# A change to a kernel

A Trainium2 kernel in Tile. Each change is traced through the code before it is run; then its result is given, and at the end why.

## The inputs

From the reference program:

~~~python
kernel_name = 'mk_gnn_ffn_d4_gnn_r8_32a928'
~~~

The reference program's inputs, by name, type and shape:

~~~text
x: float32 [256, 768]
src: int32 [4096]
dst: int32 [4096]
edge_type_3: int32 [4096]
L0_gnn_query_embs: float32 [8, 64, 768]
L0_gnn_W_rel1: float32 [3, 768, 768]
L0_gnn_W_root1: float32 [768, 768]
L0_gnn_b1: float32 [768]
L0_gnn_W_rel2: float32 [3, 768, 768]
L0_gnn_W_root2: float32 [768, 768]
L0_gnn_b2: float32 [768]
L0_gnn_Wg: float32 [768, 1536]
L0_gnn_bg: float32 [768]
L0_gnn_Wq: float32 [768, 1536]
L0_gnn_bq: float32 [768]
L0_ffn_g1: float32 [768]
L0_ffn_b1: float32 [768]
L0_ffn_g2: float32 [768]
L0_ffn_b2: float32 [768]
L0_ffn_Wr: float32 [768]
L0_ffn_br: float32 []
L0_ffn_Wq: float32 [768, 768]
L0_ffn_bq: float32 [768]
L0_ffn_Wk: float32 [768, 768]
L0_ffn_bk: float32 [768]
L0_ffn_Wv: float32 [768, 768]
L0_ffn_bv: float32 [768]
L0_ffn_Wo: float32 [768, 768]
L0_ffn_bo: float32 [768]
L0_ffn_Wm: float32 [768, 768]
L0_ffn_bm: float32 [768]
L0_ffn_W1: float32 [768, 384]
L0_ffn_bf1: float32 [384]
L0_ffn_W2: float32 [384, 768]
L0_ffn_bf2: float32 [768]
L1_gnn_W1: float32 [768, 1024]
L1_gnn_a_src1: float32 [4, 256]
L1_gnn_a_dst1: float32 [4, 256]
L1_gnn_b1: float32 [1024]
L1_gnn_g1: float32 [1024]
L1_gnn_be1: float32 [1024]
L1_gnn_Wr1: float32 [768, 1024]
L1_gnn_br1: float32 [1024]
L1_gnn_W2: float32 [1024, 768]
L1_gnn_a_src2: float32 [1, 768]
L1_gnn_a_dst2: float32 [1, 768]
L1_gnn_b2: float32 [768]
L1_gnn_g2: float32 [768]
L1_gnn_be2: float32 [768]
L1_gnn_Wr2: float32 [1024, 768]
L1_gnn_br2: float32 [768]
L1_ffn_Wr: float32 [8, 768]
L1_ffn_Wi: float32 [8, 384, 768]
L1_ffn_bi: float32 [8, 384]
L1_ffn_Wo: float32 [8, 768, 384]
L1_ffn_bo: float32 [8, 768]
L2_gnn_W1: float32 [1024, 768]
L2_gnn_att_src1: float32 [8, 128]
L2_gnn_att_dst1: float32 [8, 128]
L2_gnn_b1: float32 [1024]
L2_gnn_W2: float32 [768, 1024]
L2_gnn_att_src2: float32 [1, 768]
L2_gnn_att_dst2: float32 [1, 768]
L2_gnn_b2: float32 [768]
L2_ffn_gate_w: float32 [8, 768]
L2_ffn_gate_b: float32 [8]
L2_ffn_W1: float32 [8, 768, 768]
L2_ffn_B1: float32 [8, 768]
L2_ffn_W3: float32 [8, 768, 768]
L2_ffn_B3: float32 [8, 768]
L2_ffn_W2: float32 [8, 384, 768]
L2_ffn_B2: float32 [8, 768]
L2_ffn_Ws1: float32 [768, 768]
L2_ffn_Bs1: float32 [768]
L2_ffn_Ws3: float32 [768, 768]
L2_ffn_Bs3: float32 [768]
L2_ffn_Ws2: float32 [384, 768]
L2_ffn_Bs2: float32 [768]
L3_gnn_W: float32 [64, 64]
L3_gnn_attn_l: float32 [1, 12, 64]
L3_gnn_attn_r: float32 [1, 12, 64]
L3_gnn_W_res: float32 [64, 64]
L3_ffn_W_qkv: float32 [2304, 768]
L3_ffn_b_qkv: float32 [2304]
L3_ffn_W_gate: float32 [8, 768]
L3_ffn_b_gate: float32 [8]
L3_ffn_A: float32 [8, 16, 768]
L3_ffn_B_lora: float32 [8, 2304, 16]
L3_ffn_W_proj: float32 [768, 768]
L3_ffn_b_proj: float32 [768]
~~~

## The kernel

This version passes the check below. Parts that the changes do not touch are left out, as marked.

~~~python
from contextlib import ExitStack
import concourse.bass as bass
import concourse.tile as tile
from concourse import mybir
from concourse._compat import with_exitstack
from concourse.masks import make_identity
F32 = mybir.dt.float32
BF16 = mybir.dt.bfloat16
F16 = mybir.dt.float16
I32 = mybir.dt.int32
AF = mybir.ActivationFunctionType
OP = mybir.AluOpType
AX = mybir.AxisListType
P = 128
N = 256
NC = 2
D = 768
KD = D // P
NE = 4096
NREL = 3
NB, LQ = 8, 64
# ... lines 22 to 25 left out
COLS = [
    ("L0_gnn_b1", 6), ("L0_gnn_b2", 6), ("L0_gnn_bq", 6),
# ... lines 28 to 32 left out
COL_AT = {}
NCOL = 0
for _n, _c in COLS:
    COL_AT[_n] = NCOL
    NCOL += _c
SMALL = [("L0_ffn_br", 1), ("L2_ffn_gate_b", 8), ("L3_ffn_b_gate", 8)]
SMALL_AT = {}
NSMALL = 0
for _n, _c in SMALL:
    SMALL_AT[_n] = NSMALL
    NSMALL += _c
@with_exitstack
def graph_ffn_stack_kernel(ctx: ExitStack, tc: tile.TileContext, a: dict, out: bass.AP):
    nc = tc.nc
    const = ctx.enter_context(tc.tile_pool(name="const", bufs=1))
    small = ctx.enter_context(tc.tile_pool(name="small", bufs=2))
# ... lines 49 to 63 stand in the diff
        return small.tile(shape, dtype, tag=name, name=name, bufs=bufs)
    def load_w(src, name):
        K, M = src.shape
        kc = K // P
        view = src.rearrange("(c p) n -> p c n", p=P)
        if kc * M <= KD * D:
            t = wpool.tile([P, kc, M], F32, tag="w", name=name)
            nc.sync.dma_start(t, view)
            return lambda k, lo, hi: t[:, k, lo:hi]
        if kc > KD:
            h = kc // 2
            ts = []
            for i in range(2):
                t = wpool.tile([P, h, M], F32, tag="w", name=f"{name}_{i}")
                nc.sync.dma_start(t, view[:, i * h:(i + 1) * h, :])
                ts.append(t)
# ... lines 80 to 82 left out
        for i in range(2):
            t = wpool.tile([P, kc, h], F32, tag="w", name=f"{name}_{i}")
            nc.sync.dma_start(t, view[:, :, i * h:(i + 1) * h])
            ts.append(t)
        return lambda k, lo, hi: ts[lo // h][:, k, lo - (lo // h) * h:hi - (lo // h) * h]
    def mm_t(ps, w, lo, xT, kcs, start=True, stop=True):
        for k in range(kcs):
            nc.tensor.matmul(ps, w(k, lo, lo + P), xT[:, k, :], start=start and k == 0, stop=stop and k == kcs - 1)
    def mm_n(acc, w, xT, kcs, c, m, stop=True):
        h = m // 2
        for i in range(2):
            for k in range(kcs):
                nc.tensor.matmul(acc[:, i, :h], xT[:, k, c * P:(c + 1) * P], w(k, i * h, (i + 1) * h),
                                 start=k == 0, stop=stop and k == kcs - 1)
# ... lines 97 to 106 stand in the diff
    nc.gpsimd.dma_start(smalls, a["smalls"].partition_broadcast(P))
    def col(name, i):
        at = COL_AT[name] + i
        return cols[:, at:at + 1]
    qcols = const.tile([P, 2, KD], F32, name="qcols")
    for i, n in enumerate(("L0_ffn_bq", "L3_ffn_b_qkv")):
# ... lines 113 to 122 stand in the diff
        nch = 2
        w = d // nch
        stats = st([P, NC, nch, 6], "ln_stats")
        mv = st([P, NC, 2], "ln_mv")
        rs = st([P, NC], "ln_rs")
        for c in range(NC):
            for j in range(nch):
                nc.vector.bn_stats(stats[:, c, j, :], src[:, c, j * w:(j + 1) * w])
            nc.vector.bn_aggr(mv[:, c, :], stats[:, c, :, :])
        nc.scalar.activation(rs, mv[:, :, 1], AF.Sqrt, bias=eps_t)
        nc.vector.reciprocal(rs, rs)
        for c in range(NC):
            nc.vector.tensor_scalar(dst[:, c, :], src[:, c, :], mv[:, c, 0:1], rs[:, c:c + 1],
                                    op0=OP.subtract, op1=OP.mult)
            if g is not None:
                nc.vector.tensor_tensor(dst[:, c, :], dst[:, c, :], g, OP.mult)
                nc.vector.tensor_tensor(dst[:, c, :], dst[:, c, :], b, OP.add)
    def to_t(src, dst, kcs):
        for k in range(0, kcs, 2):
            ps = bank("ps_tr").rearrange("p (k n) -> p k n", k=2)
            for j in range(2):
                for c in range(NC):
                    nc.tensor.transpose(ps[:, j, c * P:(c + 1) * P], src[:, c, (k + j) * P:(k + j + 1) * P], ident)
            nc.scalar.copy(dst[:, k:k + 2, :], ps)
    def row_bcast(dst, col_of, n):
        for i in range(0, n, 2):
            w = min(2, n - i)
            ps = bank("ps_row").rearrange("p (k n) -> p k n", k=2)
            for j in range(w):
                for c in range(NC):
                    nc.tensor.matmul(ps[:, j, c * P:(c + 1) * P], col_of(c, i + j).to_broadcast([P, P]), ident,
                                     start=True, stop=True)
            nc.scalar.copy(dst[:, i:i + w, :], ps[:, :w, :])
    def rank_mask(v, n, k, name):
# ... lines 157 to 160 left out
        nc.vector.tensor_tensor(gt, other, own, OP.is_gt)
        nc.vector.tensor_tensor(eq, other, own, OP.is_equal)
        nc.vector.tensor_tensor(eq, eq, tri[:, None, :n, :n].to_broadcast([P, NC, n, n]), OP.mult)
# ... lines 164 to 169 left out
    def softmax8(v):
        m = st([P, NC], "sm_m")
        nc.vector.tensor_reduce(m, v, AX.X, OP.max)
        nc.vector.tensor_tensor(v, v, m[:, :, None].to_broadcast([P, NC, 8]), OP.subtract)
        nc.scalar.activation(v, v, AF.Exp)
    def normalize8(v):
# ... lines 176 to 178 left out
        nc.vector.tensor_tensor(v, v, s[:, :, None].to_broadcast([P, NC, 8]), OP.mult)
    def router(xT, wr):
        wrt = st([P, KD, 8], "router_w")
        nc.sync.dma_start(wrt, wr.rearrange("(c p) e -> p c e", p=P))
        ps = bank("ps_router")
# ... lines 184 to 190 left out
    def attention(pool, qT, kT, v, ctxT):
        def weigh(hp):
            acc = acc2("lg_acc")
            lg = acc.rearrange("p j (c n) -> p j c n", c=NC)
            for c in range(NC):
                for j in range(2):
                    r = slice(j * 64, (j + 1) * 64)
                    nc.tensor.matmul(lg[:, j, c, :], qT[r, hp, c * P:(c + 1) * P], kT[r, hp, :], start=True, stop=True)
            m = st([P, 2, NC], "at_m", bufs=3)
            nc.vector.tensor_reduce(m, lg, AX.X, OP.max, negate=True)
            pr = pool.tile([P, 2, NC, N], F32, tag="at_p", name="at_p", bufs=3)
            s = st([P, 2, NC], "at_s", bufs=3)
            for j in range(2):
                for c in range(NC):
                    nc.scalar.activation(pr[:, j, c, :], lg[:, j, c, :], AF.Exp, bias=m[:, j, c:c + 1],
                                         accum_out=s[:, j, c:c + 1])
            nc.vector.reciprocal(s, s)
            for j in range(2):
                for c in range(NC):
                    nc.vector.tensor_scalar(pr[:, j, c, :], pr[:, j, c, :], s[:, j, c:c + 1], None, op0=OP.mult)
            return pr
        def mix(hp, pr):
            pt = pool.tile([P, 2, NC, N], F32, tag="at_pt", name="at_pt", bufs=2)
            for j in range(2):
                ps = bank("ps_pt").rearrange("p (k n) -> p k n", k=NC)
                for k in range(NC):
                    for c in range(NC):
                        nc.tensor.transpose(ps[:, k, c * P:(c + 1) * P], pr[:, j, c, k * P:(k + 1) * P], ident)
                (nc.vector.tensor_copy if j == 0 else nc.scalar.copy)(pt[:, j, :, :], ps)
            ps = bank("ps_ctx")[:, :N]
            for k in range(NC):
                for j in range(2):
                    h = 2 * hp + j
                    nc.tensor.matmul(ps[j * 64:(j + 1) * 64, :], v[:, k, h * 64:(h + 1) * 64], pt[:, j, k, :],
                                     start=k == 0, stop=k == NC - 1)
            nc.scalar.copy(ctxT[:, hp, :], ps)
        ahead = [weigh(0), weigh(1)]
        for hp in range(KD):
            mix(hp, ahead.pop(0))
            if hp + 2 < KD:
                ahead.append(weigh(hp + 2))
    def gat(pool, xl, H, C, asrc, adst, cnt, neg, clamp, post):
        hc = H * C
        a2 = st([P, 2, NC, H], f"gat_a{H}")
        for w, row in enumerate((asrc, adst)):
            for c in range(NC):
                tmp = pool.tile([P, hc], F32, tag="gat_tmp", name="gat_tmp")
                nc.vector.tensor_tensor(tmp, xl[:, c, :], row, OP.mult)
# ... lines 239 to 241 left out
        for d in range(NC):
# ... lines 243 to 246 left out
            nc.vector.scalar_tensor_tensor(ef, zf, 0.2, zf, op0=OP.mult, op1=OP.max)
# ... lines 248 to 250 left out
            nc.vector.tensor_tensor(e, e, m[:, :, None].to_broadcast([P, H, N]), OP.subtract)
            nc.scalar.activation(e, e, AF.Exp)
            nc.vector.tensor_tensor(e, e, cnt[:, d, None, :].to_broadcast([P, H, N]), OP.mult)
# ... lines 254 to 258 left out
            for h in range(0, H, 2):
                w = min(2, H - h)
                ps = bank("ps_pt").rearrange("p (h s n) -> p h s n", h=2, s=NC)
                for j in range(w):
                    for s in range(NC):
                        nc.tensor.transpose(ps[:, j, s, :], e[:, h + j, s * P:(s + 1) * P], ident)
                nc.scalar.copy(pt[:, h:h + w, :, :], ps[:, :w, :, :])
            acc = acc2("gat_acc")
# ... lines 267 to 272 left out
                        nc.tensor.matmul(acc[:, i, lo - i * half:lo - i * half + w], pt[:, h, s, :],
                                         xl[:, s, lo:lo + w], start=s == 0, stop=s == NC - 1)
            post(d, acc, rs)
    def scaled(dst, acc, rs, H, C):
        half = H * C // 2
        if H == 1:
            nc.vector.tensor_scalar(halves(dst), acc[:, :, :half], rs, None, op0=OP.mult)
            return
        h2 = H // 2
        for i in range(2):
            nc.vector.tensor_tensor(
                dst[:, i * half:(i + 1) * half].rearrange("p (h c) -> p h c", h=h2),
                acc[:, i, :half].rearrange("p (h c) -> p h c", h=h2),
# ... lines 286 to 296 stand in the diff
        def feature_tile(name):
            return g0t.tile([P, KD, N], F32, tag="t", name=name)
        xn = wtile("xn", (NC, D))
# ... lines 300 to 310 stand in the diff
        qT = g0.tile([P, KD, NB * LQ], F32, name="qT")
        nc.sync.dma_start(qT, a["L0_gnn_qT"].rearrange("(c p) n -> p c n", p=P))
        bg = g0.tile([P, KD], F32, name="bg")
        nc.gpsimd.dma_start(bg, a["L0_gnn_bg"].rearrange("(c p) -> p c", p=P))
        w_gb = load_w(a["L0_gnn_WgBT"], "w_gb")
        w_ga = load_w(a["L0_gnn_WgAT"], "w_ga")
        zs = [wtile("z", (NC, D)) for _ in range(NREL)]
        pieces = [(r, c, i) for r in range(NREL) for c in range(NC) for i in range(2)]
# ... lines 319 to 324 stand in the diff
            nc.vector.scalar_tensor_tensor(key, idf[:, 2, :], float(N), idf[:, 1, :], op0=OP.mult, op1=OP.add)
            iota_h = gp.tile([P, NREL * N], F16, name="iota_h")
            nc.vector.tensor_copy(iota_h, iota_i)
            accs = [acc2(f"cnt_acc{s}") for s in range(NC)]
            last = NE // P - 1
            for e in range(NE // P):
                src1 = oh.tile([P, N], BF16, name="src1")
                nc.vector.tensor_scalar(src1, iota_h[:, :N], idf[:, 0, e:e + 1], None, op0=OP.is_equal)
                key1 = oh.tile([P, NREL * N], BF16, name="key1")
                nc.vector.tensor_scalar(key1, iota_h, key[:, e:e + 1], None, op0=OP.is_equal)
                for s in range(NC):
                    for i in range(2):
                        nc.tensor.matmul(accs[s][:, i, :384], src1[:, s * P:(s + 1) * P], key1[:, i * 384:(i + 1) * 384],
                                         start=e == 0, stop=e == last)
                if e % 4 == 3:
                    r, c, i = pieces.pop(0)
                    z_of(ws[r], hT, zs[r], c, i)
            for s in range(NC):
                nc.vector.tensor_copy(halves(relT[:, s, :, :].rearrange("p r n -> p (r n)")), accs[s][:, :, :384])
            ones = gp.tile([P, P], F32, name="ones")
            nc.vector.memset(ones, 1.0)
            deg = acc2("deg")
# ... lines 347 to 350 left out
                                     start=s == 0, stop=s == NC - 1)
            allT = gp.tile([P, NC, N], F32, name="allT")
            nc.vector.tensor_tensor(allT, relT[:, :, 0, :], relT[:, :, 1, :], OP.add)
            nc.vector.tensor_tensor(allT, allT, relT[:, :, 2, :], OP.add)
            rdeg = gp.tile([P, NREL, N], F32, name="rdeg")
            nc.vector.tensor_scalar(halves(rdeg.rearrange("p r n -> p (r n)")), deg[:, :, :384], 1.0, None, op0=OP.max)
            nc.vector.reciprocal(rdeg, rdeg)
            for s in range(NC):
                nc.vector.tensor_tensor(relT[:, s, :, :], relT[:, s, :, :], rdeg, OP.mult)
            for r, c, i in pieces:
                z_of(ws[r], hT, zs[r], c, i)
            ps = bank("ps_cnt").rearrange("p (d n) -> p d n", d=NC)
# ... lines 363 to 369 stand in the diff
        gb = gt.tile([P, 2, NB, D], BF16, name="gb")
        sela = gt.tile([P, 8, LQ], BF16, name="sela")
        selb = gt.tile([P, 2, 8, LQ], BF16, name="selb")
        nc.vector.tensor_copy(sela[0:64], ident[0:64, None, 0:64].to_broadcast([64, 8, LQ]))
        nc.vector.tensor_copy(sela[64:P], ident[64:P, None, 64:P].to_broadcast([64, 8, LQ]))
        id16 = ident[64:P, 64:P].rearrange("p (t n) -> p t n", t=4)
        nodes = gt.tile([P, 16], F32, name="nodes")
        nc.vector.tensor_tensor(nodes[64:P], id16[:, 0, :], id16[:, 1, :], OP.add)
        nc.vector.tensor_tensor(nodes[64:P], nodes[64:P], id16[:, 2, :], OP.add)
# ... lines 379 to 392 stand in the diff
            for k in range(KD):
                pin(nc.tensor.matmul(ps, qT[:, k, c * P:(c + 1) * P], w(k, i * 384, (i + 1) * 384),
# ... lines 395 to 407 stand in the diff
            ps = side_bank("ps_hg")[:, :384]
            for k in range(KD):
                pin(nc.tensor.matmul(ps, hT[:, k, c * P:(c + 1) * P], w(k, i * 384, (i + 1) * 384),
# ... lines 411 to 429 stand in the diff
            al_ps[c] = [one_bank("al", "ps_alpha")[:, :384] for _ in range(2)]
            for i in range(2):
                for k in range(KD):
# ... lines 433 to 439 stand in the diff
        def alpha_gates(w, qiT, c):
            for f in range(KD):
                while not all((b, f) in summed and steps[0] >= summed[b, f] + 5 for b in range(c * 4, c * 4 + 4)):
                    yield
                for i in range(2):
                    pin(nc.tensor.matmul(al_ps[c][i], qiT[:, f, c * P:(c + 1) * P], w(f, i * 384, (i + 1) * 384),
                                         start=False, stop=f == KD - 1))
                    yield
# ... lines 448 to 487 stand in the diff
            if layer == 0:
                run(q_terms(w_gb, 0, 0), q_terms(w_gb, 0, 1))
            gT = feature_tile("gT")
            for o in range(KD):
                ps = bank("ps_rgcn")[:, :N]
                mm_t(ps, w_root, o * P, hT, KD, stop=False)
                for r in range(NREL):
                    for s in range(NC):
                        nc.tensor.matmul(ps, zs[r][:, s, o * P:(o + 1) * P], relT[:, s, r, :],
                                         start=False, stop=r == NREL - 1 and s == NC - 1)
                nc.scalar.activation(gT[:, o, :], ps, AF.Relu, bias=col(bias, o))
            run(node_terms(w_ga, gT, 0, 0), node_terms(w_ga, gT, 0, 1))
            wa = load_w(a["L0_gnn_WqAT"], "w_qa")
            wb = load_w(a["L0_gnn_WqBT"], "w_qb")
            qiT = g0.tile([P, KD, N], F32, tag="qiT", name="qiT")
            nT = feature_tile("nT")
            qy = one_bank("qy", "ps_qy")
# ... lines 505 to 519 stand in the diff
                for u in range(2):
                    acc = acc2("gate_acc")
                    for i in range(2):
                        pin(nc.tensor.matmul(acc[:, i, :], ga[:, b, fs], sela, start=True, stop=False))
# ... lines 524 to 529 stand in the diff
            def total(b, f, g):
                pin(nc.vector.tensor_reduce(qiT[:, f, b * NPB:(b + 1) * NPB], g, AX.X, OP.add))
                summed[b, f] = steps[0]
            half = NB // 2
            units = [(b, f) for b in range(half) for f in range(KD)]
            units += [(b, f) for f in range(KD) for b in range(half, NB)]
            waiting, before = [], None
# ... lines 537 to 545 stand in the diff
                    waiting.append((b, f, g))
                    continue
                late, waiting = waiting, []
                if before is not None:
                    total(*before)
                total(*late[0])
                pin(nc.vector.tensor_tensor(g, g, q_ps[:, None, :].to_broadcast([P, NPB, LQ]), OP.mult))
# ... lines 553 to 574 stand in the diff
    def row(name):
        src = a[name]
        t = rows.tile([P, 1024], F32, tag="row", name="row")[:, :src.shape[0]]
        nc.gpsimd.dma_start(t, src.partition_broadcast(P))
        return t
    with tc.tile_pool(name="f0", bufs=4) as f0, tc.tile_pool(name="f0t", bufs=5) as f0t, \
            tc.tile_pool(name="f0a", bufs=3) as f0a:
        def nat(name):
            return f0.tile([P, NC, D], F32, tag="nat", name=name)
        def tr(name):
            return f0t.tile([P, KD, N], F32, tag="t", name=name)
        hs = nat("hs")
        layernorm(x, hs, D)
        nrm = nat("nrm")
        layernorm(hs, nrm, D, row("L0_ffn_g1"), row("L0_ffn_b1"))
        nT = tr("nT")
        to_t(nrm, nT, KD)
        before = f0a.tile([P, NC, N], F32, name="before", bufs=1)
        for c in range(NC):
            bi = f0a.tile([P, N], I32, name="before_i", bufs=2)
            nc.gpsimd.iota(bi, pattern=[[1, N]], base=-c * P, channel_multiplier=-1)
            nc.vector.tensor_scalar(before[:, c, :], bi, 0.0, None, op0=OP.is_lt)
        ps = bank("ps_score")[:, :N]
        for k in range(KD):
            nc.tensor.matmul(ps, col("L0_ffn_Wr", k).to_broadcast([P, P]), nT[:, k, :], start=k == 0, stop=k == KD - 1)
        sc = f0a.tile([P, N], F32, name="sc", bufs=1)
        at = SMALL_AT["L0_ffn_br"]
        nc.scalar.activation(sc, ps, AF.Sigmoid, bias=smalls[:, at:at + 1])
# ... lines 603 to 606 left out
        for c in range(NC):
            t1 = f0a.tile([P, N], F32, name="t1", bufs=2)
            t2 = f0a.tile([P, N], F32, name="t2", bufs=2)
            nc.vector.tensor_tensor(t1[:, :P], sc[:, c * P:(c + 1) * P], ident, OP.mult)
            nc.vector.tensor_reduce(own[:, c:c + 1], t1[:, :P], AX.X, OP.add)
            nc.vector.tensor_scalar(t1, sc, own[:, c:c + 1], None, op0=OP.is_lt)
            nc.vector.scalar_tensor_tensor(t2, sc, own[:, c:c + 1], before[:, c, :], op0=OP.is_equal, op1=OP.mult)
# ... lines 614 to 622 left out
        nc.vector.tensor_scalar(wcol, own, tot, None, op0=OP.mult)
        ps = bank("ps_pool")
# ... lines 625 to 631 left out
        for dst, wn in ((aT, "L0_ffn_Wq"), (kT, "L0_ffn_Wk")):
            w = load_w(a[wn], "w_qk")
            for o in range(KD):
                ps = bank("ps_qk")[:, :N]
                mm_t(ps, w, o * P, nT, KD)
                if dst is aT:
                    nc.scalar.activation(dst[:, o, :], ps, AF.Identity, bias=qcols[:, 0, o:o + 1], scale=QSCALE)
                else:
                    nc.scalar.activation(dst[:, o, :], ps, AF.Identity, bias=col("L0_ffn_bk", o))
# ... lines 641 to 643 left out
        for c in range(NC):
            acc = acc2("v_acc")
            mm_n(acc, w, nT, KD, c, D)
# ... lines 647 to 650 left out
        for f in range(KD):
            nc.vector.scalar_tensor_tensor(mT[:, f, :], sc, pooled[:, f:f + 1], nT[:, f, :], op0=OP.mult, op1=OP.add)
# ... lines 653 to 655 left out
        for c in range(NC):
            acc = acc2("o_acc")
            mm_n(acc, w, cT, KD, c, D)
            nc.vector.tensor_tensor(halves(ao[:, c, :]), acc[:, :, :384], halves(bo), OP.add)
            nc.vector.tensor_scalar(ao[:, c, :], ao[:, c, :], mask[:, c:c + 1], None, op0=OP.mult)
# ... lines 661 to 663 left out
        for c in range(NC):
            acc = acc2("m_acc")
            mm_n(acc, w, mT, KD, c, D)
            nc.vector.tensor_tensor(halves(hh[:, c, :]), acc[:, :, :384], halves(bm), OP.add)
            nc.vector.scalar_tensor_tensor(hh[:, c, :], hh[:, c, :], keep[:, c:c + 1], ao[:, c, :],
                                           op0=OP.mult, op1=OP.add)
# ... lines 670 to 675 left out
        for o in range(3):
            ps = bank("ps_f1")[:, :N]
            mm_t(ps, w, o * P, n2T, KD)
            nc.scalar.activation(fT[:, o, :], ps, AF.Gelu, bias=col("L0_ffn_bf1", o))
        w = load_w(a["L0_ffn_W2"], "w_f2")
        bf2 = row("L0_ffn_bf2")
        for c in range(NC):
            nc.vector.tensor_tensor(hh[:, c, :], hh[:, c, :], bf2, OP.add)
            nc.vector.tensor_tensor(x[:, c, :], x[:, c, :], hh[:, c, :], OP.add)
            acc = acc2("f2_acc")
            mm_n(acc, w, fT, 3, c, D)
            nc.vector.tensor_tensor(halves(x[:, c, :]), acc[:, :, :384], halves(x[:, c, :]), OP.add)
    nc.vector.tensor_scalar(neg, cnt, 0.0, -BIG, op0=OP.is_equal, op1=OP.mult)
    nc.vector.tensor_copy(cnt1, cnt)
    for d in range(NC):
        nc.vector.tensor_tensor(cnt1[:, d, d * P:(d + 1) * P], cnt[:, d, d * P:(d + 1) * P], ident, OP.add)
    nc.vector.tensor_scalar(neg1, cnt1, 0.0, -BIG, op0=OP.is_equal, op1=OP.mult)
    with tc.tile_pool(name="g1", bufs=1) as g1, tc.tile_pool(name="g1a", bufs=2) as g1a:
# ... lines 694 to 700 left out
        for c in range(NC):
            acc = acc2("xl_acc")
            mm_n(acc, w, h0T, KD, c, hc)
            nc.scalar.copy(halves(xl[:, c, :]), acc)
# ... lines 705 to 713 left out
        for c in range(NC):
            nc.vector.scalar_tensor_tensor(h1[:, c, :], h1[:, c, :], 0.0, br1, op0=OP.max, op1=OP.add)
            acc = acc2("r1_acc")
# ... lines 717 to 722 left out
        for c in range(NC):
            acc = acc2("xl2_acc")
            mm_n(acc, w, h1T, 8, c, D)
            nc.scalar.copy(halves(xl2[:, c, :]), acc[:, :, :384])
# ... lines 727 to 735 left out
        for c in range(NC):
            nc.vector.tensor_tensor(h2[:, c, :], h2[:, c, :], br2, OP.add)
            nc.vector.tensor_tensor(x[:, c, :], x[:, c, :], h2[:, c, :], OP.add)
            acc = acc2("r2_acc")
# ... lines 740 to 744 left out
    def weights_t(pool, cw, n, name):
        cwT = pool.tile([n, N], F32, name=name)
        nc.vector.memset(cwT, 1.0)
        ps = bank("ps_cw")
        for c in range(NC):
            nc.tensor.transpose(ps[:8, c * P:(c + 1) * P], cw[:, c, :], ident)
        nc.vector.tensor_copy(cwT[:8, :], ps[:8, :N])
        return cwT
    def down(accs, gT, w, first):
        for c in range(NC):
            for i in range(2):
                for k in range(3):
                    nc.tensor.matmul(accs[c][:, i, :384], gT[:, k, c * P:(c + 1) * P],
                                     w(k, i * 384, (i + 1) * 384), start=first and k == 0, stop=False)
# ... lines 759 to 763 left out
    with tc.tile_pool(name="f1", bufs=1) as f1, tc.tile_pool(name="f1a", bufs=3) as f1a:
# ... lines 765 to 773 left out
        nc.vector.tensor_tensor(cw, cw, mask, OP.mult)
# ... lines 775 to 778 left out
        accs = [acc2(f"moe_acc{c}") for c in range(NC)]
        for e in range(8):
            wi = load_w(a["L1_ffn_WiT"][e], "w_i")
            wo = load_w(a["L1_ffn_WoT"][e], "w_o")
            gT = f1a.tile([P, 3, N], F32, name="gT1")
            for o in range(3):
                ps = bank("ps_i")[:, :N]
                mm_t(ps, wi, o * P, xT, KD)
                nc.scalar.activation(gT[:, o, :], ps, AF.Gelu, bias=col("L1_ffn_bi", e * 3 + o))
            nc.vector.tensor_tensor(gT, gT, wrow[:, e, None, :].to_broadcast([P, 3, N]), OP.mult)
            down(accs, gT, wo, e == 0)
        down_bias(accs, cwT, bo)
        add_acc(accs)
    with tc.tile_pool(name="g2", bufs=1) as g2, tc.tile_pool(name="g2a", bufs=2) as g2a:
# ... lines 793 to 799 left out
        for c in range(NC):
            acc = acc2("xl3_acc")
            mm_n(acc, w, xT, KD, c, hc)
            nc.scalar.copy(halves(xl[:, c, :]), acc)
# ... lines 804 to 809 left out
        gat(g2a, xl, 8, 128, asrc, adst, cnt, neg, OP.add, post)
# ... lines 811 to 814 left out
        for c in range(NC):
            acc = acc2("xl4_acc")
            mm_n(acc, w, h1T, 8, c, D)
            nc.scalar.copy(halves(xl2[:, c, :]), acc[:, :, :384])
# ... lines 819 to 824 left out
        gat(g2a, xl2, 1, D, asrc, adst, cnt, neg, OP.add, post)
    with tc.tile_pool(name="f2", bufs=1) as f2, tc.tile_pool(name="f2a", bufs=3) as f2a:
# ... lines 827 to 836 left out
        at = SMALL_AT["L2_ffn_gate_b"]
        s8 = st([P, NC, 8], "s8")
        nc.vector.tensor_tensor(s8, cw, smalls[:, None, at:at + 8].to_broadcast([P, NC, 8]), OP.add)
        sg = st([P, NC, 4], "sg")
        nc.vector.tensor_reduce(sg, s8.rearrange("p c (g j) -> p c g j", g=4), AX.X, OP.add)
        gm = rank_mask(sg, 4, 2, "mask4")
        gneg = st([P, NC, 4], "gneg")
        nc.vector.tensor_scalar(gneg, gm, 1.0, BIG, op0=OP.subtract, op1=OP.mult)
        s4 = s8.rearrange("p c (g j) -> p (c g) j", g=4)
        for t, op in ((gm, OP.mult), (gneg, OP.add)):
            nc.vector.tensor_tensor(s4, s4, t.rearrange("p c g -> p (c g)")[:, :, None].to_broadcast([P, NC * 4, 2]), op)
        mask = rank_mask(s8, 8, 2, "mask8")
        nc.vector.tensor_tensor(cw, cw, mask, OP.mult)
# ... lines 850 to 852 left out
        accs = [acc2(f"moe2_acc{c}") for c in range(NC)]
        for e in range(9):
# ... lines 855 to 861 left out
            gT = f2a.tile([P, 3, N], F32, name="gT2")
            for o in range(3):
                p1, p3 = (bank(f"ps_e{i}").rearrange("p (k n) -> p k n", k=2) for i in range(2))
# ... lines 865 to 868 left out
                for j in range(2):
                    nc.scalar.activation(h[:, j, :], p1[:, j, :], AF.Identity, bias=col(c1[0], c1[1] + j * 3 + o))
                for j in range(2):
                    nc.vector.scalar_tensor_tensor(h[:, j, :], p3[:, j, :], col(c3[0], c3[1] + j * 3 + o), h[:, j, :],
                                                   op0=OP.add, op1=OP.mult)
# ... lines 874 to 876 left out
                nc.scalar.activation(sgm, h[:, 0, :], AF.Sigmoid, scale=1.702)
                if e < 8:
                    nc.gpsimd.tensor_tensor(sgm, sgm, wrow[:, e, :], OP.mult)
                nc.vector.scalar_tensor_tensor(gT[:, o, :], h[:, 1, :], 1.0, h[:, 0, :], op0=OP.add, op1=OP.mult)
                nc.vector.tensor_tensor(gT[:, o, :], gT[:, o, :], sgm, OP.mult)
            down(accs, gT, w2, e == 0)
        down_bias(accs, cwT, b2)
        add_acc(accs)
    with tc.tile_pool(name="g3", bufs=1) as g3, tc.tile_pool(name="g3a", bufs=2) as g3a:
# ... lines 886 to 896 left out
        for i, dst in enumerate((ft, res)):
            for c in range(NC):
                acc = acc2("ft_acc")
# ... lines 900 to 902 left out
                nc.scalar.copy(halves(dst[:, c, :]), acc[:, :, :384])
# ... lines 904 to 908 left out
        gat(g3a, ft, 12, 64, row("L3_gnn_attn_l"), row("L3_gnn_attn_r"), cnt, neg, OP.max, post)
    with tc.tile_pool(name="f3", bufs=1) as f3, tc.tile_pool(name="f3a", bufs=3) as f3a:
# ... lines 911 to 914 left out
        wa = load_w(a["L3_ffn_AT"], "w_a")
# ... lines 916 to 918 left out
        at = SMALL_AT["L3_ffn_b_gate"]
        nc.vector.tensor_tensor(cw, cw, smalls[:, None, at:at + 8].to_broadcast([P, NC, 8]), OP.add)
# ... lines 921 to 923 left out
        nc.vector.scalar_tensor_tensor(cw.rearrange("p c e -> p (c e)"), cw.rearrange("p c e -> p (c e)"), 2.0,
                                       mask.rearrange("p c e -> p (c e)"), op0=OP.mult, op1=OP.mult)
        ad = f3.tile([P, NC, P], F32, name="ad")
        ps = bank("ps_ad").rearrange("p (c n) -> p c n", c=4)
        for c in range(NC):
            for k in range(KD):
                nc.tensor.matmul(ps[:, c, :], xT[:, k, c * P:(c + 1) * P], wa(k, 0, P), start=k == 0, stop=k == KD - 1)
        for c in range(NC):
            nc.vector.tensor_tensor(ad[:, c, :].rearrange("p (e r) -> p e r", e=8),
                                    ps[:, c, :].rearrange("p (e r) -> p e r", e=8),
                                    cw[:, c, :, None].to_broadcast([P, 8, 16]), OP.mult)
        adT = f3.tile([P, N], F32, name="adT")
        ps = bank("ps_adT")[:, :N]
        for c in range(NC):
            nc.tensor.transpose(ps[:, c * P:(c + 1) * P], ad[:, c, :], ident)
        nc.scalar.copy(adT, ps)
        aT = f3.tile([P, KD, N], F32, name="aT6")
        kT = f3.tile([P, KD, N], F32, name="kT6")
        for i, dst in enumerate((aT, kT)):
            w = load_w(a["L3_ffn_W_qkvT"][:, i * D:(i + 1) * D], "w_qk3")
            for o in range(KD):
                ps = bank("ps_qk3")[:, :N]
# ... lines 946 to 948 left out
                if i == 0:
                    nc.scalar.activation(dst[:, o, :], ps, AF.Identity, bias=qcols[:, 1, o:o + 1], scale=QSCALE)
                else:
                    nc.scalar.activation(dst[:, o, :], ps, AF.Identity, bias=col("L3_ffn_b_qkv", i * KD + o))
# ... lines 953 to 955 left out
        for c in range(NC):
            acc = acc2("v3_acc")
# ... lines 958 to 968 left out
        for c in range(NC):
            nc.vector.tensor_tensor(x[:, c, :], x[:, c, :], bp, OP.add)
            acc = acc2("p_acc")
# ... lines 972 to 974 left out
def _laid_out(inputs):
    import numpy as np
    i = {k: np.asarray(v) for k, v in inputs.items()}
    def split(w, axis):
        return np.concatenate([np.take(w, range(0, w.shape[axis], 2), axis), np.take(w, range(1, w.shape[axis], 2), axis)], axis)
# ... lines 980 to 990 left out
    a["L0_gnn_qT"] = i["L0_gnn_query_embs"].reshape(NB * LQ, D).T
# ... lines 992 to 1015 left out
    a["cols"] = np.concatenate([as_col[n].reshape(-1, P).T for n, _ in COLS], 1)
    a["smalls"] = np.concatenate([i[n].reshape(-1) for n, _ in SMALL])
    return {n: np.ascontiguousarray(v) for n, v in a.items()}
def kernel(**inputs):
    import concourse.bacc as _bacc
    from concourse.bass_utils import run_bass_kernel_spmd as _run
# ... lines 1022 to 1031 left out
~~~

## The check

Each version is built for the chip and then run in the instruction-level simulator with its race detector on. The run must end, and the outputs must be finite and agree with the reference within bounds. A version can fail by a data race, a semaphore race, a deadlock, NaN or inf, wrong values, a read of memory that it has not written, or a refusal by the build. The simulator fills memory that was never written with NaN and refuses most reads of bytes that still belong to an earlier tile. Tile gives a tile its slot at its first write; tiles of one tag take their slots in the order in which the code first writes them, while other ready work may be reordered; a deadlock over slots is found when the kernel is built.

## Change 1, to the kernel above

~~~diff
--- before.py
+++ after.py
@@ -49,15 +49,15 @@
     wpool = ctx.enter_context(tc.tile_pool(name="weights", bufs=4))
     psum = ctx.enter_context(tc.tile_pool(name="psum", bufs=1, space=bass.MemoryType.PSUM))
     psacc = ctx.enter_context(tc.tile_pool(name="psacc", bufs=2, space=bass.MemoryType.PSUM))
-    turn = [0]
+    turn, side = [0], [0]
     def one_bank(tag, name):
         return psum.tile([P, 512], F32, tag=tag, name=name, bufs=2 if tag == "al" else 1)
     def bank(name="ps"):
         turn[0] += 1
         return one_bank(("al", "sd", "al", "qy")[turn[0] % 4], name)
     def side_bank(name):
-        turn[0] += 1
-        return one_bank(("al", "sd", "al")[turn[0] % 3], name)
+        side[0] += 1
+        return one_bank("sd" if side[0] % 3 == 1 else "al", name)
     def acc2(name="acc"):
         return psacc.tile([P, 2, 512], F32, tag="acc", name=name)
     def st(shape, name, dtype=F32, bufs=2):
@@ -97,10 +97,10 @@
     def halves(t):
         return t.rearrange("p (a n) -> p a n", a=2)
     x = const.tile([P, NC, D], F32, name="x")
-    nc.sync.dma_start(x, a["x"].rearrange("(c p) d -> p c d", p=P))
+    nc.scalar.dma_start(x, a["x"].rearrange("(c p) d -> p c d", p=P))
     ids = const.tile([P, 3, NE // P], I32, name="ids")
     for i, n in enumerate(("src", "dst", "edge_type_3")):
-        nc.scalar.dma_start(ids[:, i, :], a[n].rearrange("(p c) -> p c", p=P))
+        nc.sync.dma_start(ids[:, i, :], a[n].rearrange("(p c) -> p c", p=P))
     cols = const.tile([P, NCOL], F32, name="cols")
     nc.gpsimd.dma_start(cols, a["cols"])
     smalls = const.tile([P, NSMALL], F32, name="smalls")
@@ -113,10 +113,7 @@
         nc.vector.tensor_scalar(qcols[:, i, :], cols[:, COL_AT[n]:COL_AT[n] + KD], QSCALE, None, op0=OP.mult)
     ident = const.tile([P, P], F32, name="ident")
     make_identity(nc, ident)
-    tri_i = const.tile([P, 8, 8], I32, name="tri_i")
-    nc.gpsimd.iota(tri_i, pattern=[[1, 8], [-1, 8]], base=0, channel_multiplier=0)
     tri = const.tile([P, 8, 8], F32, name="tri")
-    nc.vector.tensor_scalar(tri, tri_i, 0.0, None, op0=OP.is_gt)
     eps_t = const.tile([P, 1], F32, name="eps_t")
     nc.vector.memset(eps_t, EPS)
     def layernorm(src, dst, d, g=None, b=None):
@@ -286,11 +283,11 @@
                 rs[:, i * h2:(i + 1) * h2, None].to_broadcast([P, h2, C]), OP.mult)
     rel_ctx = ExitStack()
     relT = rel_ctx.enter_context(tc.tile_pool(name="relp", bufs=1)).tile([P, NC, NREL, N], F32, name="relT")
-    cnt = const.tile([P, NC, N], F32, name="cnt")
+    kept = ctx.enter_context(tc.tile_pool(name="kept", bufs=1, space=bass.MemoryType.DRAM)).tile([P, NC, N], F32, name="kept")
     pin = tc.keep_in_program_order
     dram = rel_ctx.enter_context(tc.tile_pool(name="dram", bufs=2, space=bass.MemoryType.DRAM))
     with tc.tile_pool(name="g0", bufs=1) as g0, tc.tile_pool(name="g0t", bufs=2) as g0t, \
-            tc.tile_pool(name="g0s", bufs=2) as g0s, tc.tile_pool(name="g0w", bufs=5) as g0w:
+            tc.tile_pool(name="g0s", bufs=3) as g0s, tc.tile_pool(name="g0w", bufs=5) as g0w:
         def wtile(name, shape):
             n = shape[0] * shape[1]
             return g0w.tile([P, 2048], F32, tag="z", name=name)[:, :n].rearrange("p (a b) -> p a b", a=shape[0])
@@ -300,11 +297,13 @@
         layernorm(x, xn, D)
         hT = feature_tile("xT")
         to_t(xn, hT, KD)
-        def z_of(w, hT, z, c, i):
+        def z_of(w, hT, z, c, i, fixed=False):
             ps = bank("ps_z")[:, :384]
             for k in range(KD):
-                nc.tensor.matmul(ps, hT[:, k, c * P:(c + 1) * P], w(k, i * 384, (i + 1) * 384),
-                                 start=k == 0, stop=k == KD - 1)
+                mm = nc.tensor.matmul(ps, hT[:, k, c * P:(c + 1) * P], w(k, i * 384, (i + 1) * 384),
+                                      start=k == 0, stop=k == KD - 1)
+                if fixed:
+                    pin(mm)
             nc.scalar.copy(z[:, c, i * 384:(i + 1) * 384], ps)
         ws = [load_w(a["L0_gnn_W_rel1"][r], "w_rel") for r in range(NREL)]
         w_root = load_w(a["L0_gnn_W_root1"], "w_root")
@@ -319,6 +318,9 @@
         with tc.tile_pool(name="graph", bufs=1) as gp, tc.tile_pool(name="onehot", bufs=5) as oh:
             iota_i = gp.tile([P, NREL * N], I32, name="iota_i")
             nc.gpsimd.iota(iota_i, pattern=[[1, NREL * N]], base=0, channel_multiplier=0)
+            tri_i = gp.tile([P, 8, 8], I32, name="tri_i")
+            nc.gpsimd.iota(tri_i, pattern=[[1, 8], [-1, 8]], base=0, channel_multiplier=0)
+            nc.vector.tensor_scalar(tri, tri_i, 0.0, None, op0=OP.is_gt)
             idf = gp.tile([P, 3, NE // P], F32, name="idf")
             nc.vector.tensor_copy(idf, ids)
             key = gp.tile([P, NE // P], F32, name="key")
@@ -363,7 +365,9 @@
             for d in range(NC):
                 for s in range(NC):
                     nc.tensor.transpose(ps[:, d, s * P:(s + 1) * P], allT[:, s, d * P:(d + 1) * P], ident)
-            nc.vector.tensor_copy(cnt, ps)
+            cnt0 = gp.tile([P, NC, N], F32, name="cnt0")
+            nc.vector.tensor_copy(cnt0, ps)
+            nc.sync.dma_start(kept, cnt0)
         gate_ctx = ExitStack()
         gt = gate_ctx.enter_context(tc.tile_pool(name="gate", bufs=1))
         ga = gt.tile([P, NB, D], BF16, name="ga")
@@ -379,14 +383,23 @@
         for i in range(2):
             nc.vector.tensor_copy(selb[0:64, i], ident[0:64, None, 0:64].to_broadcast([64, 8, LQ]))
             nc.vector.tensor_copy(selb[64:P, i], nodes[64:P, i * 8:(i + 1) * 8, None].to_broadcast([64, 8, LQ]))
-        def split3(ps, name):
+        steps, pending = [0], []
+        def later(n, *fns):
+            pending.append((steps[0] + n, fns))
+        def flush():
+            due = [e for e in pending if e[0] <= steps[0]]
+            pending[:] = [e for e in pending if e[0] > steps[0]]
+            for _, fns in sorted(due, key=lambda e: e[0]):
+                for fn in fns:
+                    fn()
+        def split3(ps, name, then):
             t = g0s.tile([P, 576], F32, tag="stg", name=name)
             parts = t.bitcast(BF16).rearrange("p (s d) -> p s d", s=3)
-            nc.scalar.copy(parts[:, 0, :], ps)
-            nc.vector.tensor_tensor(ps, ps, parts[:, 0, :], OP.subtract)
-            nc.scalar.copy(parts[:, 1, :], ps)
-            nc.vector.tensor_tensor(parts[:, 2, :], ps, parts[:, 1, :], OP.subtract)
-            return parts
+            later(0, lambda: pin(nc.scalar.copy(parts[:, 0, :], ps)))
+            later(1, lambda: pin(nc.vector.tensor_tensor(ps, ps, parts[:, 0, :], OP.subtract)))
+            later(6, lambda: pin(nc.scalar.copy(parts[:, 1, :], ps)))
+            later(7, lambda: pin(nc.vector.tensor_tensor(parts[:, 2, :], ps, parts[:, 1, :], OP.subtract)))
+            later(7, lambda: then(parts))
         def q_terms(w, c, i):
             fs = slice(i * 384, (i + 1) * 384)
             ps = side_bank("ps_qg")[:, :384]
@@ -395,13 +408,14 @@
                                      start=k == 0, stop=k == KD - 1))
                 if k < KD - 1:
                     yield
-            parts = split3(ps, "qg")
-            for j in range(2):
-                b, r = c * 2 + j, slice(j * 64, (j + 1) * 64)
-                nc.sync.dma_start(ga[0:64, b, fs], parts[r, 0, :])
-                nc.sync.dma_start(ga[64:P, b, fs], parts[r, 1, :])
-                for u in range(2):
-                    nc.sync.dma_start(gb[0:64, u, b, fs], parts[r, 2, :])
+            def place(parts):
+                for j in range(2):
+                    b, r = c * 2 + j, slice(j * 64, (j + 1) * 64)
+                    nc.sync.dma_start(ga[0:64, b, fs], parts[r, 0, :])
+                    nc.sync.dma_start(ga[64:P, b, fs], parts[r, 1, :])
+                    for u in range(2):
+                        nc.sync.dma_start(gb[0:64, u, b, fs], parts[r, 2, :])
+            split3(ps, "qg", place)
             yield
         def node_terms(w, hT, c, i):
             fs = slice(i * 384, (i + 1) * 384)
@@ -411,19 +425,20 @@
                                      start=k == 0, stop=k == KD - 1))
                 if k < KD - 1:
                     yield
-            parts = split3(ps, "hg")
-            rows = dram.tile([P, 3, 384], BF16, tag="rows", name="hg_rows")
-            nc.sync.dma_start(rows, parts)
-            j0 = 0
-            if c == 0:
-                j0 = 1
+            def place(parts):
+                rows = dram.tile([P, 3, 384], BF16, tag="rows", name="hg_rows")
+                nc.sync.dma_start(rows, parts)
+                j0 = 0
+                if c == 0:
+                    j0 = 1
+                    for u in range(2):
+                        for s in range(3):
+                            nc.sync.dma_start(gb[64 + s * 16:80 + s * 16, u, 0, fs], parts[u * 16:(u + 1) * 16, s, :])
+                v = rows.rearrange("(j u n) s d -> u s n j d", j=4, u=2)
                 for u in range(2):
                     for s in range(3):
-                        nc.sync.dma_start(gb[64 + s * 16:80 + s * 16, u, 0, fs], parts[u * 16:(u + 1) * 16, s, :])
-            v = rows.rearrange("(j u n) s d -> u s n j d", j=4, u=2)
-            for u in range(2):
-                for s in range(3):
-                    nc.sync.dma_start(gb[64 + s * 16:80 + s * 16, u, c * 4 + j0:(c + 1) * 4, fs], v[u, s][:, j0:, :])
+                        nc.sync.dma_start(gb[64 + s * 16:80 + s * 16, u, c * 4 + j0:(c + 1) * 4, fs], v[u, s][:, j0:, :])
+            split3(ps, "hg", place)
             yield
         al_ps = {}
         def alpha_nodes(w, hT, c):
@@ -433,7 +448,7 @@
                     pin(nc.tensor.matmul(al_ps[c][i], hT[:, k, c * P:(c + 1) * P], w(k, i * 384, (i + 1) * 384),
                                          start=k == 0, stop=False))
                     yield
-        summed, steps = {}, [0]
+        summed = {}
         def pause(n):
             for _ in range(n):
                 yield
@@ -448,40 +463,57 @@
         def blend(hT, qiT, nT, qy, c):
             cs = slice(c * P, (c + 1) * P)
             als = []
+            def take():
+                for i in range(2):
+                    als.append(g0s.tile([P, 576], F32, tag="stg", name="al")[:, :384])
+                    pin(nc.scalar.copy(als[i], al_ps[c][i]))
+            first, gap = (3, 9) if c == 0 else (2, 1)
+            later(1, take)
+            for t in range(3):
+                ks = slice(t * 2, t * 2 + 2)
+                at = 256 if c == 0 or t != 1 else 0
+                th = qy[:, at:at + 256].rearrange("p (k n) -> p k n", k=2)
+                old, new = hT[:, ks, cs], nT[:, ks, cs]
+                sg = []
+                def turn_up(t=t, th=th, ks=ks, sg=sg):
+                    tag = "sd" if c == 0 or t == 0 else "al"
+                    sg.append(one_bank(tag, "ps_blend")[:, :256].rearrange("p (k n) -> p k n", k=2))
+                    for k in range(2):
+                        o = t * 2 + k
+                        pin(nc.tensor.transpose(sg[0][:, k, :], als[o // 3][:, (o % 3) * P:(o % 3 + 1) * P], ident))
+                    pin(nc.scalar.activation(th, qiT[:, ks, cs], AF.Tanh))
+                def weigh(t=t, th=th, old=old, new=new, sg=sg):
+                    pin(nc.vector.tensor_tensor(new, th, old, OP.subtract))
+                    for k in range(2):
+                        pin(nc.scalar.activation(sg[0][:, k, :], sg[0][:, k, :], AF.Sigmoid,
+                                                 bias=col("L0_gnn_bq", t * 2 + k)))
+                def mix(th=th, old=old, new=new, sg=sg):
+                    pin(nc.vector.tensor_tensor(th, sg[0], new, OP.mult))
+                    pin(nc.vector.tensor_tensor(new, th, old, OP.add))
+                later(first + gap * t, turn_up)
+                later(first + gap * t + (c == 0), weigh)
+                later(first + gap * t + 2 * (c == 0), mix)
+            return iter(())
+        def residual(hT, c):
+            while c == 0 and pending:
+                yield
             for t in range(2):
-                als.append(g0s.tile([P, 576], F32, tag="stg", name="al")[:, :384])
-                nc.scalar.copy(als[t], al_ps[c][t])
-            yield
-            yield
-            for t in range(2):
-                ks = slice(t * 3, t * 3 + 3)
-                sg = one_bank(("sd", "al")[t], "ps_blend")[:, :384].rearrange("p (k n) -> p k n", k=3)
-                for k in range(3):
-                    pin(nc.tensor.transpose(sg[:, k, :], als[t][:, k * P:(k + 1) * P], ident))
-                th = qy[:, P:].rearrange("p (k n) -> p k n", k=3)
-                nc.scalar.activation(th, qiT[:, ks, cs], AF.Tanh)
-                nc.vector.tensor_tensor(nT[:, ks, cs], th, hT[:, ks, cs], OP.subtract)
-                for k in range(3):
-                    nc.scalar.activation(sg[:, k, :], sg[:, k, :], AF.Sigmoid, bias=col("L0_gnn_bq", t * 3 + k))
-                nc.vector.tensor_tensor(th, sg, nT[:, ks, cs], OP.mult)
-                nc.vector.tensor_tensor(nT[:, ks, cs], th, hT[:, ks, cs], OP.add)
-                yield
-        def residual(hT, c):
-            for t in range(2):
+                yield from pause(6)
                 ps = one_bank("sd", "ps_h")[:, :384]
                 for k in range(3):
                     pin(nc.tensor.transpose(ps[:, k * P:(k + 1) * P], hT[:, t * 3 + k, c * P:(c + 1) * P], ident))
                 xs = x[:, c, t * 384:(t + 1) * 384]
-                nc.vector.tensor_tensor(xs, ps, xs, OP.add)
-                yield
+                pin(nc.vector.tensor_tensor(xs, ps, xs, OP.add))
         def run(*gens):
-            steps[0] += 100
             for g in gens:
                 for _ in g:
-                    pass
-        def chained(*gens):
-            for g in gens:
-                yield from g
+                    steps[0] += 100
+                    flush()
+                steps[0] += 100
+                flush()
+        def chained(*makers):
+            for make in makers:
+                yield from make()
         for layer in range(2):
             summed.clear()
             bias = ("L0_gnn_b1", "L0_gnn_b2")[layer]
@@ -505,15 +537,19 @@
             if layer == 0:
                 ws = [load_w(a["L0_gnn_W_rel2"][r], "w_rel") for r in range(NREL)]
                 run(q_terms(w_gb, 1, 0))
-                beside = chained(q_terms(w_gb, 1, 1), node_terms(w_ga, gT, 1, 0), q_terms(w_gb, 2, 0),
-                                 q_terms(w_gb, 3, 0), node_terms(w_ga, gT, 1, 1), q_terms(w_gb, 2, 1),
-                                 q_terms(w_gb, 3, 1), alpha_nodes(wa, gT, 0), alpha_gates(wb, qiT, 0),
-                                 blend(gT, qiT, nT, qy, 0), pause(3), alpha_nodes(wa, gT, 1), alpha_gates(wb, qiT, 1))
+                side[0] = 0
+                beside = chained(lambda: q_terms(w_gb, 1, 1), lambda: node_terms(w_ga, gT, 1, 0),
+                                 lambda: q_terms(w_gb, 2, 0), lambda: q_terms(w_gb, 3, 0),
+                                 lambda: node_terms(w_ga, gT, 1, 1), lambda: q_terms(w_gb, 2, 1),
+                                 lambda: q_terms(w_gb, 3, 1), lambda: pause(2), lambda: alpha_nodes(wa, gT, 0),
+                                 lambda: alpha_gates(wb, qiT, 0), lambda: blend(gT, qiT, nT, qy, 0),
+                                 lambda: pause(3), lambda: alpha_nodes(wa, gT, 1), lambda: alpha_gates(wb, qiT, 1))
             else:
                 run(node_terms(w_ga, gT, 1, 0))
-                beside = chained(node_terms(w_ga, gT, 1, 1), alpha_nodes(wa, gT, 0), alpha_gates(wb, qiT, 0),
-                                 blend(gT, qiT, nT, qy, 0), pause(4), residual(nT, 0),
-                                 alpha_nodes(wa, gT, 1), alpha_gates(wb, qiT, 1))
+                side[0] = 0
+                beside = chained(lambda: node_terms(w_ga, gT, 1, 1), lambda: pause(10), lambda: alpha_nodes(wa, gT, 0),
+                                 lambda: alpha_gates(wb, qiT, 0), lambda: blend(gT, qiT, nT, qy, 0),
+                                 lambda: pause(3), lambda: alpha_nodes(wa, gT, 1), lambda: alpha_gates(wb, qiT, 1))
             def form(b, f):
                 fs = slice(f * P, (f + 1) * P)
                 g = wtile("gate", (NPB, LQ))
@@ -524,6 +560,7 @@
                         pin(nc.tensor.matmul(acc[:, i, :], gb[0:112, u, b, fs], selb[0:112, i], start=False, stop=True))
                     steps[0] += 1
                     next(beside, None)
+                    flush()
                     pin(nc.scalar.activation(g[:, u * 16:(u + 1) * 16, :].rearrange("p n l -> p (n l)"),
                                              acc.rearrange("p a n -> p (a n)"), AF.Sigmoid, bias=bg[:, f:f + 1]))
                 return g
@@ -537,9 +574,9 @@
             for n, (b, f) in enumerate(units):
                 q = qT[:, f, b * LQ:(b + 1) * LQ]
                 if n % 3 == 2:
-                    at = (n // 3) % 2 * LQ
+                    at = (n // 3) % 4 * LQ
                     q_ps = qy[:, at:at + LQ]
-                    nc.scalar.copy(q_ps, q)
+                    pin(nc.scalar.copy(q_ps, q))
                 g = form(b, f)
                 if n % 3 != 2:
                     pin(nc.gpsimd.tensor_tensor(g, g, q[:, None, :].to_broadcast([P, NPB, LQ]), OP.mult))
@@ -553,22 +590,36 @@
                 total(b, f, g)
                 before = late[1]
             total(*before)
-            run(beside, blend(gT, qiT, nT, qy, 1))
-            hT = nT
+            for _ in beside:
+                steps[0] += 1
+                flush()
+            hT, more = nT, []
             if layer == 0:
                 w_root = load_w(a["L0_gnn_W_root2"], "w_root")
                 w_ga = load_w(a["L0_gnn_WgAT"], "w_ga")
                 zs = [wtile("z", (NC, D)) for _ in range(NREL)]
-                for c in range(NC):
-                    for r in range(NREL):
-                        for i in range(2):
-                            z_of(ws[r], hT, zs[r], c, i)
-            else:
-                run(residual(hT, 1))
+                more = [(r, c, i) for c in range(NC) for r in range(NREL) for i in range(2)]
+            while pending:
+                steps[0] += 1
+                flush()
+                if more:
+                    r, c, i = more.pop(0)
+                    z_of(ws[r], hT, zs[r], c, i, True)
+            blend(gT, qiT, nT, qy, 1)
+            while pending or more:
+                steps[0] += 1
+                flush()
+                if more:
+                    r, c, i = more.pop(0)
+                    z_of(ws[r], hT, zs[r], c, i, True)
+            if layer == 1:
+                run(residual(hT, 0), residual(hT, 1))
         gate_ctx.close()
     rel_ctx.close()
     rows = ctx.enter_context(tc.tile_pool(name="rows", bufs=6))
     masks = ctx.enter_context(tc.tile_pool(name="masks", bufs=1))
+    cnt = masks.tile([P, NC, N], F32, name="cnt")
+    nc.sync.dma_start(cnt, kept)
     neg = masks.tile([P, NC, N], F32, name="neg")
     cnt1 = masks.tile([P, NC, N], F32, name="cnt1")
     neg1 = masks.tile([P, NC, N], F32, name="neg1")
~~~

### Trace

1. The diff in order, without judgement.
 - `side_bank` gets its own counter `side`. Tags are `sd` when `side % 3 == 1`, else `al`. `bank` keeps `turn` and the tuple `("al","sd","al","qy")`.
 - The loads of `x` and `ids` swap their issuing queues.
 - `tri_i` moves to the `graph` pool, and `tri` is written there.
 - `cnt` becomes `cnt0` in SBUF plus DRAM `kept`, reloaded into `masks`.
 - `g0s` grows to 3 buffers.
 - `z_of` gains `fixed`, which pins its matmuls.
 - `split3` and `blend` become deferred work through `later` and `flush`.
 - `run` and `chained` are rewritten.
 - `q_ps` rotates over four 64-column places, and its copy is pinned.
 - The layer tail mixes `flush()` with pinned `z_of` pieces.
 - Residuals move to the end of layer 1.

2. Constants and `cnt`. `tri` is written by `tensor_scalar(tri, tri_i, ...)` in the graph block, and its only printed reader is `rank_mask`, called from later layers. `cnt0` is a VectorE copy from PSUM. The DMA to `kept` reads SBUF, so no DMA touches PSUM. `nc.sync.dma_start(cnt, kept)` precedes `neg` and `cnt1`. Both DRAM accesses go through one Tile tile, so the write orders the read. The queue swap moves complete loads whose readers are tracked. Closed.

3. `split3`. Does a bank come round too early? A `q_terms` unit takes 6 steps, and its last reader comes 7 steps after its end. With `side` reset to 0, the seven layer-0 units take sd, al, al, sd, al, al, sd and end at steps 6, 12, 18, 24, 30, 36, 42. Unit 1 on `sd` is finished at 13, and unit 4 writes first at 19. Unit 6 on `al` is finished at 43. `pause(2)` covers 43 and 44, so `alpha_nodes` begins at 45 with both `al` slots released. A `stg` tile lives 7 steps at a spacing of 6, so at most two are live out of 3. In `run`, each flush adds 100 steps, so entries 0, 1, 6, 7, 7 come out in that stable order. Closed.

4. Layer-0 timeline for c=0. `alpha_nodes` takes 45 to 56. Unit 22, which is (3,4), is `late[1]` and is summed at step 54. The gates for f=4 need step 59 and are reached at 65, so the gates fill 57 to 68. At 69 `blend` schedules `take` for 70 and `turn_up` for 72, 81, 90. `weigh` falls on 73, 82, 91 and `mix` on 74, 83, 92. `alpha_nodes(1)` first writes `al` at 72, after the take at 70. `th` is `qy[:, 256:512]`, and `q_ps` ends at column 3*64+64 = 256, so the columns are disjoint; Tile orders same-bank use by two engines. Closed.

5. Does `pending` survive into the tail? The unit loop ends at step 96 and the last c=0 entry is 92. `alpha_gates(1)` waits for (7,4) and (6,5), both summed at 96, hence for 101, and the loop `for _ in beside` advances `steps` until then. It terminates. The first `while pending` loop therefore runs zero times, and no piece of `more` is popped there.

6. Tail, data order. `blend(gT, qiT, nT, qy, 1)` schedules `take` at +1, and `turn_up`, `weigh`, `mix` for t=0,1,2 at +2, +3, +4. Pieces 0 to 3 are emitted after flushes +1 to +4. Pieces 0 to 5 have c=0 and read columns 0 to 127 of `nT`, complete since step 92. Piece 6, the first with c=1, comes at +7, after the last mix. No piece reads unwritten data.

7. Tail, banks. Which tag does each piece take? `z_of` calls `bank("ps_z")`, which uses `turn`. `side_bank` no longer advances `turn`, so only `bank` calls count:
 - `to_t(xn, hT, KD)`: k = 0, 2, 4, giving 3.
 - `z_of` in the edge loop: e runs 0 to 31 and `e % 4 == 3` holds 8 times, giving 11.
 - The remaining pieces: 12 - 8 = 4, giving 15.
 - `ps_cnt`: 16.
 - `ps_rgcn` for o = 0..5: 22.
 `deg` uses `acc2`; `qy` and `ps_blend` use `one_bank`; neither touches `turn`. Lines 347 to 350 are left out, but they sit inside the matmul loops of `deg`.

8. Piece 0 makes `turn` 23, and 23 % 4 = 3 selects `"qy"`. Piece 1 is 24, `al`; piece 2 is 25, `sd`; piece 3 is 26, `al`. The tag `qy` has one buffer, since `bufs=2 if tag == "al" else 1`.

9. Is the `qy` tile of this layer finished when piece 0 is emitted at +1? No. `turn_up` for c=1 writes `th` inside it with `pin(nc.scalar.activation(th, ...))` at +2, and the last reader is `pin(nc.vector.tensor_tensor(new, th, old, OP.add))` at +4. Its release needs all of these.

10. Can the scheduler place the blend first and piece 0 later? Piece 0 is called with `fixed=True`, so `pin(mm)` applies to each of its six matmuls. The transposes `pin(nc.tensor.transpose(sg[0][:, k, :], ...))` follow in the code on the same engine and are pinned too. The chain is: the piece 0 matmul needs the `qy` slot; that slot needs the t=2 mix; the mix needs `sg`; `sg` needs the transposes; the pinned transposes stand behind the piece 0 matmul. Before the change, `z_of` came after the whole blend and was not pinned, so this cycle did not exist.

11. Would another phase avoid it? Only pieces 0 to 2 precede the last mix, so `qy` would have to fall on piece 3, requiring `turn` 23 before the tail. The printed calls give 22. Recounting the possible extras: `layernorm` uses no bank, `node_terms`, `q_terms` and `split3` use `side_bank`, and `row_bcast` is not called before this point. The count stands.

12. Remaining places. Layer 1 has an empty `more`, so no piece competes for `qy`. For c=1, th at columns 0:256 (t=1) is written after all `q_ps` readers. The residual transposes run after `pending` drains. The `stg` slots are free when c=1 takes two. Nothing else fails here.

13. Weighing. The data order and side banks hold. The slot cycle on `qy` in the layer-0 tail is fixed by program order rather than timing, so it would be met while the kernel is built. The forecast is a deadlock; the residual doubt is the exact strength of `keep_in_program_order` and the few unprinted lines in the count.

Verdict before the run: it deadlocks (chance of passing: 17 in 100).

### Result

The version deadlocked.

~~~text
DeadlockException: Deadlock detected!
Tile router_w_6572 (needed by I-6573, InstDMACopy from kernel.py::179) is waiting for a slot of tag 'router_w' (without tag= or offset=, a tile's tag is its name) of pool 'small' (bufs=2); all of that tag's slots are held by router_w_4105, router_w_4944.
Tile ps_z_1758 (needed by I-1759, InstMatmult from kernel.py::303) is waiting for a slot of tag 'qy' of pool 'psum' (bufs=1); all of that tag's slots are held by ps_qy_761.
Tile w_ga_1749 (needed by I-1750, InstDMACopy from kernel.py::71) is waiting for a slot of tag 'w' of pool 'weights' (bufs=4); all of that tag's slots are held by w_rel_762, w_rel_764, w_rel_766, w_root_1747.
If the tiles on a line above must be live at the same time, raise bufs= for their tag or give some of them another tag.
  line 1079, in kernel: with tile.TileContext(nc) as tc:
~~~

## Trying a fix

Step 10 of the trace found this fault, with the count of step 8. `ps_z_1758`, waiting at `kernel.py::303`, is piece 0 of the layer-0 tail, and `ps_qy_761` holds the only `qy` slot. The pinned pieces need banks other than `qy`.

~~~diff
--- before.py
+++ after.py
@@ -299,5 +299,5 @@
         to_t(xn, hT, KD)
         def z_of(w, hT, z, c, i, fixed=False):
-            ps = bank("ps_z")[:, :384]
+            ps = (side_bank if fixed else bank)("ps_z")[:, :384]
             for k in range(KD):
                 mm = nc.tensor.matmul(ps, hT[:, k, c * P:(c + 1) * P], w(k, i * 384, (i + 1) * 384),
~~~

The pinned pieces now rotate over `sd` and `al` only. For c=1 each blend group opens and finishes its bank within one flush, and the takes come before piece 0, so every slot they need is released by earlier code. Twelve calls fewer leave `turn % 4` unchanged for layer 1. The risk is a fault that the deadlock hid, such as one in layer 1 or in the DRAM round trip of `cnt`; a pass is still likely. Chance of passing: 82 in 100.

The patched version passed the check.

The run confirms that the pinned pieces can take `sd` and `al` without a deadlock, and that no fault hid behind this one for the check; the patched version was not run on a chip. The patch cures the fault. It gives up `qy` for the pieces even after the last mix, when that bank is free. By the count of step 11, setting `turn` to 23 before the tail would be another place to mend; that was not run.

## Why change 1 failed

The rule, from the check's text and the code: tiles of one tag take their slots in code order, and here the matmuls and transposes of the tail, all of them pinned, keep code order on TensorE. So pinned work must not wait for a slot whose holder's last users depend on instructions pinned behind that work; with one buffer, as for `qy`, the one holder decides. Before the change, `z_of` came after the whole blend and was not pinned.

On a chip. The build stops while the instructions are being ordered, so no program exists and nothing reaches a chip.

The trace in hindsight. The forecast was right, by the right cause. Steps 7 to 10 decided it: the count of 22, the tag of piece 0, and the pinned matmul ahead of the pinned transposes. Step 7 rested on left-out lines inside the `deg` loops, and step 10 on the unprinted strength of `keep_in_program_order`. The message settles that a z piece waits for `qy`, and the stall fits the pinned order. The ids also support step 5: between I-1750 and `ps_z_1758` there is room for exactly three `z` tiles and the two tiles and two copies of `take`, so no piece came out of the first loop. The trace named no second fault, and the patched version, with the pieces taken off `qy`, showed none. It did not mention the waits for the tags `w` and `router_w`, which went away with the same one-line patch. Step 11 is wrong in one detail: `split3` calls no bank function and only works on the bank it is given, which leaves the count at 22.

To carry over. When pinned work is interleaved with deferred work and takes its PSUM tag from a rotating counter, compute the counter at that point and check that no piece must wait for a slot whose holder has users, on any engine, that depend on instructions pinned behind the piece on its own engine.
